# A change to a kernel

A Trainium2 kernel in raw Bass. Each change is traced through the code before it is run; then its result is given, and at the end why.

## The inputs

From the reference program:

~~~python
kernel_name = 'mk_vit_tower_postln_d2_tok_img768_r4_66b065'
~~~

The reference program's inputs, by name, type and shape:

~~~text
x: float32 [32, 3, 84, 84]
L0_tok_conv_w: float32 [192, 3, 16, 16]
L0_tok_conv_b: float32 [192]
L0_tok_pos_table: float32 [1024, 192]
L0_attn_Wq: float32 [192, 48]
L0_attn_Wkv: float32 [192, 384]
L0_attn_Wproj: float32 [192, 192]
L0_attn_bproj: float32 [192]
L0_ffn_Wg: float32 [192, 8]
L0_ffn_W1: float32 [8, 192, 768]
L0_ffn_b1: float32 [8, 768]
L0_ffn_W2: float32 [8, 768, 192]
L0_ffn_b2: float32 [8, 192]
L1_attn_Wq: float32 [192, 384]
L1_attn_Wk: float32 [192, 384]
L1_attn_Wv: float32 [192, 192]
L1_attn_lambda_p: float32 [12, 1, 1]
L1_attn_Wo: float32 [192, 192]
L1_attn_bo: float32 [192]
L1_ffn_Wg: float32 [8, 192]
L1_ffn_bg: float32 [8]
L1_ffn_Wqkv: float32 [576, 192]
L1_ffn_bqkv: float32 [576]
L1_ffn_Wproj: float32 [192, 192]
L1_ffn_bproj: float32 [192]
L1_ffn_A: float32 [8, 16, 192]
L1_ffn_ba: float32 [8, 16]
L1_ffn_Bm: float32 [8, 576, 16]
L1_ffn_bb: float32 [8, 576]
~~~

## The kernel

This version passes the check below. Parts that the changes do not touch are left out, as marked.

~~~python
from contextlib import ExitStack
import concourse.bass as bass
from concourse import mybir
F32 = mybir.dt.float32
F32R = mybir.dt.float32r
BF16 = mybir.dt.bfloat16
I32 = mybir.dt.int32
ALU = mybir.AluOpType
ACT = mybir.ActivationFunctionType
AX = mybir.AxisListType
B, CIN, IMG, PATCH = 32, 3, 84, 16
SIDE = 32
NB = IMG // PATCH
N = NB * NB
T = B * N
C = 192
CA, CB = 128, C - 128
KP = CIN * PATCH * PATCH
KCH = KP // 128
TT = (T + 127) // 128
TP = TT * 128
PAIRS = (TT + 1) // 2
IG = 4
G = B // IG
# ... lines 25 to 27 left out
E, HID = 8, 768
HC = HID // 128
TOPK = 2
PICKS = TOPK * TT
# ... lines 32 to 40 stand in the diff
KV = 2 * C
WC = 256
H1, D1 = 12, 16
# ... lines 44 to 46 left out
CONSTS = [("ident", 128), ("mask1", HQ), ("iota8", E)]
MOEC = [("tri", 128), ("every", 128), ("iota128", 128), ("ids", 3 * PICKS), ("thr", THR), ("before", (E + 1) * E), ("over", E),
        ("iota_blk", NBLK), ("spare_row", NBLK)]
EXACT = 3 * 128 + 3 * PICKS
# ... lines 51 to 55 left out
def rows(t):
    return min(128, T - 128 * t)
def view(ap, dims):
    return bass.AP(tensor=ap.tensor, offset=ap.offset, ap=[list(ap.ap[0])] + [list(d) for d in dims])
def build(nc, io):
    with ExitStack() as ctx:
        def sb(name, shape, dt=F32, scope=ctx):
            return scope.enter_context(nc.sbuf_tensor(name, shape, dt))
        def sem(name):
            return ctx.enter_context(nc.semaphore(name))
        ps = ctx.enter_context(nc.psum_tensor("ps", [128, 8, 512], F32))
        consts = sb("consts", [128, sum(w for _, w in CONSTS)])
        w0a, w0b = (sb(n, [r, sum(w for _, w in cols)]) for n, r, cols in (("w0a", 128, W0A), ("w0b", CB + 1, W0B)))
        w1a, w1b = (sb(n, [r, sum(w for _, w in cols)]) for n, r, cols in (("w1a", 128, W1A), ("w1b", 104, W1B)))
        def col(pack, cols, name, r0=0, r1=None):
# ... lines 71 to 76 left out
        ident = col(consts, CONSTS, "ident")
        head_mask1 = col(consts, CONSTS, "mask1")
        iota8 = col(consts, CONSTS, "iota8")
        moec = sb("moec", [128, sum(w for _, w in MOEC)])
        moec_h = sb("moec_h", [128, EXACT], BF16)
        tri, every, iota128, ids = (col(moec_h, MOEC[:4], n) for n in ("tri", "every", "iota128", "ids"))
        thresholds, before, over_base = (col(moec, MOEC, n) for n in ("thr", "before", "over"))
        iota_blk, spare_row = (col(moec, MOEC, n) for n in ("iota_blk", "spare_row"))
# ... lines 85 to 88 left out
        b2r = col(w0b, W0B, "b2", 0, E)
# ... lines 90 to 93 left out
        at_a, at_b = (sum(w for _, w in cols[:k]) for cols, k in ((W1A, 5), (W1B, 4)))
# ... lines 95 to 101 left out
        x_tok = sb("x_tok", [128, TT, C])
# ... lines 103 to 107 left out
        xa = sb("xa", [CA, TP])
        xb = sb("xb", [CB + 1, TP])
        xpa = sb("xpa", [CA, 32 * B])
        xpb = sb("xpb", [104, 32 * B])
        gate_w = sb("gate_w", [128, 8, G, E])
        gate_s = sb("gate_s", [128, 6, G])
        gates = sb("gates", [128, G, E])
        gatesT = sb("gatesT", [E, T])
        s0 = view(h_tok[:, 0, 0:1], [[16 * D0, 2], [D0, 16], [1, D0]])
        e0 = view(x_tok[:, 0, 0:1], [[16 * D0, 2], [D0, 16], [1, D0]])
        early = ExitStack()
        k0 = sb("k0", [128, G, H0, 32], scope=early)
        v0 = sb("v0", [128, 4, H0, IG, D0], scope=early)
        q0 = sb("q0", [128, 2, 2, B // 2, N], scope=early)
# ... lines 122 to 126 left out
        pat_lo = sb("pat_lo", [128, 2, CA + T], F32R, scope=early)
        early.close()
        late = ExitStack()
        v_bd = sb("v_bd", [128, B, 3, 64], scope=late)
        p1 = sb("p1", [128, 2, 3, HQ, 32], scope=late)
# ... lines 132 to 141 stand in the diff
        sb("beside_wqk", [128, 2336], scope=late)
        qT = sb("qT", [128, 3, 2, HALF + 8], scope=late)
# ... lines 144 to 151 stand in the diff
            pos = sb("pos", [128, 2, N], scope=first)
            wkv_hi = sb("wkv_hi", [128, 2, KV], F32R, scope=first)
            wkv_lo = sb("wkv_lo", [128, 2, KV], F32R, scope=first)
            warm = sb("warm", [128, 128], scope=first)
            x0_hi = sb("x0_hi", [CA, 32 * B], F32R, scope=first)
            x0_lo = sb("x0_lo", [CA, 32 * B], F32R, scope=first)
            x0_tail = sb("x0_tail", [128, 32 * B], F32R, scope=first)
        over_cmp = sb("over_cmp", [128, E * THR], scope=ffn)
        over_count = sb("over_count", [128, E], scope=ffn)
        over_part = sb("over_part", [128, E + 1, E], scope=ffn)
        over_at = sb("over_at", [128, E + 1], scope=ffn)
        over_to = sb("over_to", [128, E], scope=ffn)
        places = sb("places", [128, 2, TT, E], scope=ffn)
        picked = sb("picked", [128, TOPK, TT, E], scope=ffn)
        pick_at = sb("pick_at", [128, 2, PICKS], scope=ffn)
        pick_mask = sb("pick_mask", [128, TT, E], BF16, scope=ffn)
        slots = sb("slots", [128, 2, PICKS], I32, scope=ffn)
        slot_row = sb("slot_row", [128, PICKS], BF16, scope=ffn)
        in_row = sb("in_row", [128, PICKS, 128], BF16, scope=ffn)
        in_blk = sb("in_blk", [128, PICKS, NBLK], BF16, scope=ffn)
        blk_ids = sb("blk_ids", [128, PICKS, NBLK, 3], BF16, scope=ffn)
        found = sb("found", [128, NBLK, 3], scope=ffn)
        from_at = sb("from_at", [128, NBLK], scope=ffn)
        blk_cmp = sb("blk_cmp", [128, NDYN, E], scope=ffn)
        blk_sum = sb("blk_sum", [128, NDYN], scope=ffn)
        blk_expert = sb("blk_expert", [128, NDYN], I32, scope=ffn)
        unused = sb("unused", [128, NBLK], scope=ffn)
        from_row = sb("from_row", [128, NBLK], I32, scope=ffn)
# ... lines 180 to 189 stand in the diff
        x_lo = sb("x_lo", [CA, T], F32R)
        xt_hi = sb("xt_hi", [128, T], F32R)
        xt_lo = sb("xt_lo", [128, T], F32R)
        v_f = sb("v_f", [128, G, C])
        hw_tok = sb("hw_tok", [128, G, 128])
        p1T = sb("p1T", [128, 2, 3, 128])
        oa = sb("oa", [CA, T])
# ... lines 197 to 201 left out
        w_in = [sem(f"w_in{b}") for b in range(WBUF)]
        rows_out = sem("rows_out")
        gathered = [sem(f"gathered{b}") for b in range(XBUF)]
        scattered = [sem(f"scattered{b}") for b in range(YBUF)]
        y2_in = [sem(f"y2_in{p}") for p in range(PAIRS)]
        out_sent = sem("out_sent")
        pool_set = sem("pool_set")
        vbd_zero = sem("vbd_zero")
# ... lines 210 to 212 left out
        chunk_done, conv_done = sem("chunk_done"), sem("conv_done")
# ... lines 214 to 219 left out
        kv_ready = sem("kv_ready")
# ... lines 221 to 228 left out
        proj_ready = sem("proj_ready")
# ... lines 230 to 236 left out
        gT_ready, gT_done = sem("gT_ready"), sem("gT_done")
        gT_dve = sem("gT_dve")
        picks_ready, ranks_ready = sem("picks_ready"), sem("ranks_ready")
        onehot_ready, ids_ready = sem("onehot_ready"), sem("ids_ready")
        from_ready, to_ready, expert_ready = sem("from_ready"), sem("to_ready"), sem("expert_ready")
# ... lines 242 to 248 stand in the diff
        ch_act, ch_dve = sem("ch_act"), sem("ch_dve")
        v_ready, v_flat, v_placed = sem("v_ready"), sem("v_flat"), sem("v_placed")
        e_scaled = sem("e_scaled")
# ... lines 252 to 256 left out
        def wait(eng, s, value):
            if not isinstance(value, int) or value > 0:
                eng.wait_ge(s, value)
        X_BANK = [6, 7, 0, 1]
        TURN = {2: 0, 3: 1}
        def tok_bank(first, t):
            return ps[0:rows(t), first + t // 2, (t % 2) * C:(t % 2) * C + C]
        def spread(dst, src, j):
            whole = 512 // N
            cut = 512 - whole * N
            if j == 0:
                return [(view(dst[:, 0:1], [[32, whole], [1, N]]), view(src[:, 0:1], [[N, whole], [1, N]])),
                        (dst[:, 32 * whole:32 * whole + cut], src[:, whole * N:512])]
            rest = N - cut
            return [(dst[:, 32 * whole + cut:32 * whole + N], src[:, 0:rest]),
                    (view(dst[:, 32 * (whole + 1):32 * (whole + 1) + 1], [[32, B - whole - 1], [1, N]]),
                     view(src[:, rest:rest + 1], [[N, B - whole - 1], [1, N]]))]
        def dense(x):
            return x.rearrange("p (b n) -> p b n", n=N)
        def unpadded(x):
            return view(x[:, 0:1], [[32, B], [1, N]])
# ... lines 278 to 284 left out
        def images(x, n):
            return view(x[:, 32 * HALF_IMG * n:32 * HALF_IMG * n + 1], [[32, HALF_IMG], [1, N]])
        def tokens(x, n):
            return x[:, HALF * n:HALF * n + HALF].rearrange("p (b t) -> p b t", t=N)
        def adapter_out(g):
            return ps[:, HA_BANK[g], (128 + E) * (g % 3):(128 + E) * (g % 3) + 128 + E]
# ... lines 291 to 300 stand in the diff
            return (q0[rr, par, a, 8 * n:8 * n + 8, :],
                    view(ps[rr, 6 + n, N * par:N * par + 1], [[2 * N, 8], [1, N]]))
        def slotted(x, n):
            return view(x[:, 16 * B * n:16 * B * n + 1], [[32, B // 2], [1, N]])
        def dense_half(x, n):
            return view(x[:, HALF * n:HALF * n + 1], [[N, B // 2], [1, N]])
        def round_of(r):
            return ps[:, r, 0:16 * D0].rearrange("p (k e) -> p k e", e=D0)
        def keys0(g, r0, r1):
            return k0[r0:r1, g, :, 0:D0], ps[r0:r1, 4 + g % 2, 0:C].rearrange("p (h e) -> p h e", e=D0)
# ... lines 311 to 313 left out
        def reorder(h, half):
            pairs = []
            for rr in range(4):
# ... lines 317 to 321 left out
                pairs.append((view(dst, [[16 * N, 2], [2 * N, B // 4], [1, count]]),
                              view(src, [[512, 2], [2 * N, B // 4], [4, count]])))
# ... lines 324 to 331 left out
        def _(sp):
            def load(dst, src, s):
                sp.dma_start(dst, src).then_inc(s, 16)
                return 16
            for k in range(KCH):
                load(pat[:, k, :], io["pat"][128 * k:128 * k + 128, :], patch_in[k])
                if k == 1:
                    load(pos_t[:, :, :], io["pos_t"].rearrange("p (s n) -> p s n", s=2), pos_in)
            load(w0a[:, :], io["w0a"], w0_in)
            load(w0b[:, :], io["w0b"], w0_in)
# ... lines 342 to 362 stand in the diff
                e = sp.value_load(blk_expert[0:1, j - E:j - E + 1], min_val=0, max_val=E - 1)
                load_block(j, e)
            for b in range(YBUF):
                sp.wait_ge(scattered[b], 16 * len(range(b, NBLK, YBUF)))
            for p in range(PAIRS):
                t0, t1 = 2 * p, min(2 * p + 2, TT)
                n = rows(t0)
                for k in range(TOPK):
                    r0 = T * k + 128 * t0
                    load(y2[0:n, t0:t1, k, :], io["y_rows"][r0:r0 + n * (t1 - t0), :].rearrange("(t p) c -> p t c", p=n), y2_in[p])
            for t in range(TT):
                sp.wait_ge(x_ready, 3 * TT + t + 1)
                load(io["out"][128 * t:128 * t + rows(t), :], x_tok[0:rows(t), t, :], out_sent)
            sp.wait_ge(out_sent, 16 * TT)
        @block.gpsimd
        def _(pool):
            count = {}
            def fill(ap, value, s):
                pool.memset(ap, value).then_inc(s, 1)
                count[s] = count.get(s, 0) + 1
                pool.wait_ge(s, count[s])
            fill(xpb[:, :], 0.0, pool_set)
            fill(xpb[CB:CB + 1, :], 1.0, pool_set)
            fill(x0_hi[:, :].bitcast(F32), 0.0, pool_set)
            fill(x0_lo[:, :].bitcast(F32), 0.0, pool_set)
            fill(x0_tail[:, :].bitcast(F32), 0.0, pool_set)
            fill(k0[:, :, :, D0:32], 0.0, pool_set)
            fill(v0[:, :, :, :, :], 0.0, pool_set)
            fill(q0[:, :, :, :, :], 0.0, pool_set)
            fill(a0[:, :, :, :, :, D0:32], 0.0, pool_set)
            fill(o0[:, :], 1.0, pool_set)
            fill(xa[:, T:TP], 0.0, pool_set)
            fill(xb[0:CB, T:TP], 0.0, pool_set)
            fill(mv[:, :, :], 1.0, pool_set)
            fill(neg_half[:, :], -0.5, pool_set)
            fill(xb[CB:CB + 1, :], 1.0, pool_set)
# ... lines 399 to 412 left out
            for r in range(3):
                pool.wait_ge(inv_ready, r + 1)
                wait(pool, a0T_ready, r - 1)
# ... lines 416 to 420 left out
            def rsqrt(layer):
                for pair in range(PAIRS):
                    ts = slice(2 * pair, min(2 * pair + 2, TT))
                    pool.wait_ge(veps_ready, PAIRS * layer + pair + 1)
# ... lines 425 to 431 stand in the diff
            fill(ob[CB:CB + 1, :], 1.0, vbd_zero)
            fill(hwT[:, :], 0.0, vbd_zero)
            fill(lam[:, :, :, :], 1.0, vbd_zero)
            fill(xpa[:, :], 0.0, vbd_zero)
            fill(xpb[0:CB, :], 0.0, vbd_zero)
# ... lines 437 to 442 left out
            def gather(j):
                b = j % XBUF
                if j >= XBUF:
                    pool.wait_ge(xs_turned, j - XBUF + 1)
                pool.indirect_dma_start(xs[:, b, :], None, io["x_rows"], bass.IndirectOffsetOnAxis(from_row[:, j:j + 1], 0)).then_inc(gathered[b], 16)
            def scatter(j):
                b = j % YBUF
                pool.wait_ge(ys_done, j + 1)
                pool.indirect_dma_start(io["y_rows"], bass.IndirectOffsetOnAxis(to_row[:, j:j + 1], 0), ys[:, b, :], None).then_inc(scattered[b], 16)
            pool.wait_ge(rows_out, 16 * PAIRS)
            pool.wait_ge(from_ready, 1)
            for j in range(XBUF):
                gather(j)
            pool.wait_ge(to_ready, 1)
            for j in range(NBLK):
                if j + XBUF < NBLK:
                    gather(j + XBUF)
# ... lines 460 to 466 stand in the diff
            def low_parts(n):
                pool.wait_ge(x_cast, 3 * n + 1)
                if n == 0:
# ... lines 470 to 475 left out
            def place_values(call, n, first, last):
                pool.wait_ge(v_flat, 4 * call + 2 * n + 2)
                if call:
                    pool.wait_ge(o1_ready, G)
                pool.wait_ge(x_split, 2 * n + 2)
                for k in range(first, last):
                    i, h = k // HQ, k % HQ
                    src = view(v_f[32 * i:32 * i + 32, 4 * n, 16 * h:16 * h + 1], [[C, 4], [64, 3], [1, 16]])
                    dst = view(v_bd[32 * h:32 * h + 32, 4 * n * IG + i, 0, 16 * h:16 * h + 1], [[IG * C, 4], [64, 3], [1, 16]])
                    pool.tensor_copy(dst, src).then_inc(v_placed, 1)
                    pool.wait_ge(v_placed, 32 * call + 16 * n + k + 1)
            def add_sets(g):
# ... lines 488 to 491 left out
                pool.tensor_tensor(p1[:, g % 2, 0:2, :, 0:N], blk[:, :, 0], blk[:, :, 1], ALU.add)
                pool.tensor_tensor(p1[:, g % 2, 2, :, 0:N], blk[:, 0, 2], blk[:, 1, 2], ALU.add).then_inc(p1_ready, 1)
# ... lines 494 to 517 left out
        def _(pe):
            def keep_busy(bank, n, width=128):
                for _ in range(n):
                    pe.matmul(ps[:, bank, 0:width], ident, w1a[:, 0:width] if width > 128 else ident, start=True, stop=True)
            def to_channels(layer, first, tiles):
                for t in tiles:
# ... lines 524 to 535 left out
                    pe.transpose(ps[0:CB, first + 2 + t // 4, at:at + n], x_tok[0:n, t, CA:C], ident[0:n, 0:n]).then_inc(xT_ready, 1)
# ... lines 537 to 541 left out
            for k in range(KCH):
# ... lines 543 to 553 left out
                for n in range(2):
# ... lines 555 to 558 left out
                    if final:
                        mm.then_inc(conv_done, 1)
# ... lines 561 to 567 left out
            def keys_values(g):
# ... lines 569 to 584 left out
                pe.matmul(out, padded(x0_tail, g), wkv_lo[:, 1, :], start=False, stop=True).then_inc(kv_ready, 1)
# ... lines 586 to 594 left out
            def turn_a0(r):
# ... lines 596 to 599 left out
                pe.wait_ge(kv_act, G)
                pe.wait_ge(kv_dve, G)
                wait(pe, a0T_done, r - 1)
# ... lines 603 to 623 left out
            def project0(t):
# ... lines 625 to 628 left out
                mm.then_inc(proj_ready, 1)
# ... lines 630 to 660 left out
            def turn_pair(p):
                if p == 0:
                    keep_busy(1, 2)
                for t in range(2 * p, min(2 * p + 2, TT)):
                    n, at = rows(t), 128 * (t % 2)
                    pe.wait_ge(x_ready, t + 1)
                    pe.transpose(ps[:, X_BANK[p], at:at + n], x_tok[0:n, t, 0:CA], ident[0:n, 0:n])
                    mm = pe.transpose(ps[:, X_BANK[p], 256 + at:256 + at + n], x_tok[0:n, t, CB:C], ident[0:n, 0:n])
                mm.then_inc(x_turned, 1)
                if p < PAIRS - 1:
                    keep_busy(1, 2)
            def logits(p):
                pe.wait_ge(xab_done, p + 1)
                for t in range(2 * p, min(2 * p + 2, TT)):
                    cols = slice(128 * t, 128 * t + 128)
# ... lines 676 to 678 left out
            for p in range(PAIRS):
# ... lines 680 to 682 left out
            logits(PAIRS - 1).then_inc(logits_ready, 1)
            pe.wait_ge(wlate_in, 32)
            keep_busy(3, 3, 384)
            pe.wait_ge(moec_cast, 1)
            pe.wait_ge(picks_ready, 1)
            for t in range(TT - 1):
                pe.matmul(ps[:, 5, E * (t + 1):E * (TT + 1)].rearrange("p (t e) -> p t e", e=E), every, view(pick_mask[:, t, :], [[0, TT - t], [1, E]]),
                          start=(t == 0), stop=False, skip_group_check=True)
            pe.matmul(ps[:, 5, 0:E * (TT - 1)], tri, pick_mask[:, 0:TT - 1, :], start=False, stop=False, skip_group_check=True)
            n = rows(TT - 1)
            pe.matmul(ps[:, 5, E * (TT - 1):E * TT], tri[0:n, :], pick_mask[0:n, TT - 1, :], start=False, stop=False, skip_group_check=True)
            pe.matmul(ps[:, 5, E * TT:E * (TT + 1)], every[0:n, :], pick_mask[0:n, TT - 1, :], start=False, stop=True, skip_group_check=True).then_inc(ranks_ready, 1)
            pe.wait_ge(gates_ready, 1)
            for t in range(TT):
# ... lines 697 to 703 stand in the diff
                n = rows(i % TT)
                mm = pe.matmul(ps[:, 6, 0:3 * NBLK], in_row[0:n, i, :], blk_ids[0:n, i, :, :].rearrange("p b v -> p (b v)"), start=(i == 0), stop=(i == PICKS - 1))
            mm.then_inc(ids_ready, 1)
            keep_busy(3, 4, 384)
            def turn_rows(j):
                pe.wait_ge(gathered[j % XBUF], 16 * (j // XBUF + 1))
# ... lines 710 to 744 stand in the diff
            block_in(0)
            for j in range(NBLK):
                if j + 2 < NBLK:
                    turn_rows(j + 2)
# ... lines 749 to 756 stand in the diff
                    out = ps[:, V_BANKS[call][n][(g % 4) // 2], 256 * (g % 2):256 * (g % 2) + C]
                    x, w = terms[k]
                    mm = pe.matmul(out, padded(x, g), w, start=(k == 0 and g % 2 == 0), stop=(k == len(terms) - 1), skip_group_check=True)
                return mm
            def scores(call, g, slots):
                if g >= 2:
                    pe.wait_ge(s1_shifted, G * call + g - 1)
                for bank, slot, row, stack in slots:
                    for i in range(IG):
# ... lines 766 to 768 left out
                        mm = pe.matmul(ps[32 * i:32 * i + 32, 2 * (g % 2) + bank, 4 * N * slot:4 * N * slot + 4 * N],
                                       qT[row:row + 64, stack, g // 4, at:at + 32], keys, start=True, stop=True)
                mm.then_inc(s1_ready, 1)
            def turn(call, g):
                n = G * call + g
# ... lines 774 to 776 left out
                for b in range(3):
                    mm = pe.transpose(ps[:, 4, 128 * b:128 * b + 128], p1[:, g % 2, b, :, :], ident[:, :])
                mm.then_inc(p1T_ready, 1)
            def times_v(call, g):
                n = G * call + g
# ... lines 782 to 793 left out
            def project(call, t, wa, wb):
                pe.wait_ge(o1_done, G * call + last_group(t) + 1)
                if t >= 4 and t % 2 == 0:
                    pe.wait_ge(summed, PAIRS * (1 + call) + t // 2 - 1)
                cols = slice(128 * t, 128 * t + rows(t))
                out = ps[0:rows(t), PROJ_BANKS[t // 2], (t % 2) * C:(t % 2) * C + C]
                pe.matmul(out, oa[:, cols], wa, start=True, stop=False)
                pe.matmul(out, ob[:, cols], wb, start=False, stop=True).then_inc(proj_ready, 1)
            def late_steps(call, slots, wa, wb):
                for step in range(4, G + 3):
                    if step < G + 2:
                        keep_busy(2 * (step % 2), 1, 384)
                    if step < G:
# ... lines 807 to 809 left out
                    if step <= G + 1:
# ... lines 811 to 815 left out
                for t in range(TT):
                    if last_group(t) + 4 > G + 2:
                        project(call, t, wa, wb)
            to_channels(2, 4, range(4))
            pe.wait_ge(wlate_in, 32)
            pe.wait_ge(ch_act, 2)
# ... lines 822 to 828 stand in the diff
                at = (2 * C if kind == "k" else 0) + 128 * stack
                cols, tok = slice(at, at + 128), slice(n * HALF, n * HALF + HALF)
                out = ps[:, QK_BANKS[n][job], 0:HALF]
# ... lines 832 to 884 left out
            adapters(range(4, G)).then_inc(logits_ready, 1)
# ... lines 886 to 944 left out
        def _(act):
# ... lines 946 to 966 left out
            def tail_out(n):
                act.wait_ge(conv_done, n + 1)
# ... lines 969 to 975 left out
            def kv_out(g):
                act.wait_ge(kv_ready, g + 1)
# ... lines 978 to 987 left out
            def exp0(r):
                act.wait_ge(s0_shifted, r + 1)
                wait(act, a0_ready, r - 1)
# ... lines 991 to 1026 left out
            copy(moec_h[:, :], moec[:, 0:EXACT]).then_inc(moec_cast, 1)
            for p in range(PAIRS):
# ... lines 1029 to 1037 left out
            copy(wqk_hi[:, :], wqk1a).then_inc(wqk_cast, 1)
            copy(wqk_tail[0:CB, :], wqk1b).then_inc(wqk_cast, 1)
            act.wait_ge(gT_ready, 1)
            copy(gatesT[:, 0:512], ps[0:E, 0, 0:512])
# ... lines 1042 to 1051 stand in the diff
                if first == 4:
                    act.wait_ge(xT_ready, 4)
                else:
# ... lines 1055 to 1080 left out
            def exp_out(call, g):
                act.wait_ge(s1_shifted, G * call + g + 1)
# ... lines 1083 to 1086 left out
            def p1T_out(call, g):
                act.wait_ge(p1T_ready, G * call + g + 1)
                if g >= 2 or call:
                    act.wait_ge(o1_ready, G * call + g - 1)
                copy(p1T[:, g % 2, :, :], ps[:, 4, 0:384]).then_inc(p1T_done, 1)
            def o_out(call, g):
                act.wait_ge(o1_ready, G * call + g + 1)
# ... lines 1094 to 1170 left out
        def _(dve):
# ... lines 1172 to 1179 left out
            for k in range(KCH):
# ... lines 1181 to 1184 left out
                dve.tensor_tensor(lo[:, 0:CA], pat[:, k, 0:CA], hi[:, 0:CA].bitcast(F32), ALU.subtract).then_inc(pat_low, 1)
                dve.tensor_tensor(hi[:, C:WC], pat[:, k, CA:C], hi[:, CA:C].bitcast(F32), ALU.subtract).then_inc(pat_low, 1)
# ... lines 1187 to 1190 left out
                if k == 3:
                    dve.wait_ge(pos_in, 16)
                    for s, m in ((0, CA), (1, CB)):
                        dve.tensor_scalar(pos[0:m, s, :], pos_t[0:m, s, 0:N], pos_t[0:m, s, N:N + 1], None, ALU.add).then_inc(pos_ready, 1)
# ... lines 1195 to 1198 left out
            def x0_out(n):
# ... lines 1200 to 1202 left out
                dve.wait_ge(conv_done, n + 1)
                dve.tensor_tensor(dense0(xpa[:, tok]), dense0(ps[:, n, 0:HALF]), again(CA, 0), ALU.add).then_inc(x0_done, 1)
# ... lines 1205 to 1207 left out
                dve.tensor_tensor(dense0(xpb[0:CB, tok]), dense0(xpb[0:CB, tok]), again(CB, 1), ALU.add).then_inc(tail_summed, 1)
                dve.wait_ge(tail_summed, n + 1)
                dve.tensor_tensor(xpb[0:CB, tok], xpb[0:CB, tok], ps[0:CB, 2 + n, 0:HALF], ALU.add).then_inc(x0_done, 1)
# ... lines 1211 to 1240 left out
            def kv_out(g):
                dve.wait_ge(kv_ready, g + 1)
# ... lines 1243 to 1277 left out
            def stats_of(layer, pair, first, res):
                t0, t1 = 2 * pair, min(2 * pair + 2, TT)
# ... lines 1280 to 1289 left out
                elif layer == 0:
                    dve.wait_ge(proj_ready, t1)
                else:
                    dve.wait_ge(proj_ready, (layer - (layer > 1)) * TT + t1)
                    dve.tensor_tensor(h_tok[0:n, t0:t1, :], ps[0:n, first, 0:(t1 - t0) * C].rearrange("p (t c) -> p t c", c=C),
                                      res[0:n, t0:t1, :], ALU.add).then_inc(summed, 1)
                if layer:
                    dve.wait_ge(summed, PAIRS * (layer - 1) + pair + 1)
# ... lines 1298 to 1303 left out
                dve.tensor_scalar(veps[:, t0:t1], mv[:, t0:t1, 1], EPS, None, ALU.add).then_inc(veps_ready, 1)
            def normalized(layer, pair):
                dve.wait_ge(rstd_ready, PAIRS * layer + pair + 1)
# ... lines 1307 to 1318 left out
            def gating(n, factor, src):
# ... lines 1320 to 1342 left out
                if n == 0:
                    dve.tensor_tensor(pick_mask[:, :, :], W(3), W(4), ALU.add).then_inc(picks_ready, 1)
# ... lines 1345 to 1355 left out
            link(dve.tensor_tensor(over_cmp[:, :].rearrange("p (e m) -> p e m", m=THR), over(totals, THR), view(thresholds, [[0, E], [1, THR]]), ALU.is_gt))
            link(dve.tensor_reduce(over_count[:, :], over_cmp[:, :].rearrange("p (e m) -> p e m", m=THR), AX.X, ALU.add))
            link(dve.tensor_tensor(over_part[:, :, :], view(over_count[:, :], [[0, E + 1], [1, E]]), before.rearrange("p (i n) -> p i n", i=E + 1), ALU.mult))
            link(dve.tensor_reduce(over_at[:, :], over_part[:, :, :], AX.X, ALU.add))
            link(dve.scalar_tensor_tensor(over_to[:, :], over_at[:, 0:E], 128.0, over_base, ALU.mult, ALU.add))
            link(dve.scalar_tensor_tensor(places[:, 0], rank, 128.0, view(over_to[:, :], [[0, TT], [1, E]]), ALU.is_ge, ALU.mult))
            link(dve.tensor_tensor(places[:, 1], rank, places[:, 0], ALU.add))
            link(dve.tensor_tensor(picked[:, :, :, :], hot, view(places[:, 1, 0, 0:1], [[0, TOPK], [1, TT * E]]).rearrange("p k (t e) -> p k t e", e=E), ALU.mult))
            link(dve.tensor_reduce(pick_at[:, 0, :].rearrange("p (k t) -> p k t", k=TOPK), picked[:, :, :, :], AX.X, ALU.add))
            first_e = gate_s[:, 2:4, 0:TT]
            link(dve.scalar_tensor_tensor(slots[:, 0, :].rearrange("p (k t) -> p k t", k=TOPK), first_e, 128.0,
                                          pick_at[:, 0, :].rearrange("p (k t) -> p k t", k=TOPK), ALU.mult, ALU.add))
            link(dve.tensor_scalar(slots[:, 1, :], slots[:, 0, :], 7, None, ALU.arith_shift_right))
            link(dve.scalar_tensor_tensor(slot_row[:, :], slots[:, 1, :], -128.0, slots[:, 0, :], ALU.mult, ALU.add))
            link(dve.tensor_tensor(in_blk[:, :, :], over(slots[:, 1, :], NBLK), view(iota_blk, [[0, PICKS], [1, NBLK]]), ALU.is_equal))
            dve.tensor_tensor(blk_ids[:, :, :, :], over(in_blk[:, :, :], 3), view(ids, [[3, PICKS], [0, NBLK], [1, 3]]), ALU.mult)
            for k in range(TOPK):
                part = slice(TT * k, TT * k + TT)
                dve.tensor_tensor(in_row[:, part, :], over(slot_row[:, part], 128), view(iota128, [[0, TT], [1, 128]]), ALU.is_equal).then_inc(onehot_ready, 1)
            link(dve.tensor_tensor(picked[:, :, :, :], hot, view(gates[:, 0, 0:1], [[0, TOPK], [1, TT * E]]).rearrange("p k (t e) -> p k t e", e=E), ALU.mult))
            dve.tensor_reduce(pick_at[:, 1, :].rearrange("p (k t) -> p k t", k=TOPK), picked[:, :, :, :], AX.X, ALU.add)
            dve.wait_ge(ids_ready, 1)
            link(dve.tensor_copy(found[:, :, :], ps[:, 6, 0:3 * NBLK].rearrange("p (b v) -> p b v", v=3)))
            link(dve.scalar_tensor_tensor(from_at[:, :], found[:, :, 0], -1.0, found[:, :, 1], ALU.add, ALU.add))
            dve.tensor_scalar(from_row[:, :], from_at[:, :], 0.0, None, ALU.max).then_inc(from_ready, 1)
            link(dve.scalar_tensor_tensor(unused[:, :], found[:, :, 0], 0.0, spare_row, ALU.is_equal, ALU.mult))
            link(dve.tensor_tensor(unused[:, :], unused[:, :], found[:, :, 0], ALU.add))
            dve.scalar_tensor_tensor(to_row[:, :], unused[:, :], -1.0, found[:, :, 2], ALU.add, ALU.add).then_inc(to_ready, 1)
# ... lines 1384 to 1413 stand in the diff
                dve.tensor_tensor(k_bd[:, stack, :, n * HALF:n * HALF + HALF], view(src, [[0, HQ], [1, HALF]]),
                                  over(head_mask1[:, :], HALF), ALU.mult).then_inc(qk_dve, 1)
            dve.wait_ge(qk_ready, 1)
# ... lines 1417 to 1421 left out
            for out, in_ in spread(xpb[0:CB], ps[0:CB, 7, :], 1):
                ins = dve.tensor_copy(out, in_)
            ins.then_inc(ch_dve, 1)
# ... lines 1425 to 1431 stand in the diff
                def shift(g):
                    n = G * call + g
                    dve.wait_ge(s1_ready, n + 1)
                    first = 2 * (g % 2)
                    if two_sets:
                        parts = [(0, 24, view(ps[:, first, 0:1], [[512, 2], [N, 12], [1, N]]))]
                    else:
                        parts = [(0, 8, view(ps[:, first, 0:1], [[N, 8], [1, N]])), (8, 12, view(ps[:, first + 1, 0:1], [[N, 4], [1, N]]))]
# ... lines 1440 to 1450 left out
                def norm(g):
                    n = G * call + g
# ... lines 1453 to 1456 left out
                    link(dve.tensor_reduce(total, e, AX.X, ALU.add))
# ... lines 1458 to 1497 left out
def kernel(**inputs):
# ... lines 1499 to 1513 left out
    def pack(rows, cols, parts):
        out = np.zeros((rows, sum(w for _, w in cols)), np.float32)
        c = 0
        for name, width in cols:
            for r, v in parts[name]:
                out[r:r + v.shape[0], c:c + width] = v
            c += width
        return out
# ... lines 1522 to 1524 left out
    wp0[:, :D0] = a["L0_attn_Wproj"].reshape(2, 4, D0, C).transpose(1, 2, 0, 3)
    wp0[0, D0, 0] = a["L0_attn_bproj"]
    full = {
        "wkv0": a["L0_attn_Wkv"], "wq0": wq0.reshape(C, 128), "wg0": a["L0_ffn_Wg"],
        "wq1": stacked(a["L1_attn_Wq"]), "wk1": stacked(a["L1_attn_Wk"]), "wv1": a["L1_attn_Wv"],
        "wo1": a["L1_attn_Wo"], "wg2": a["L1_ffn_Wg"].T, "wa2": a["L1_ffn_A"].reshape(E * R, C).T,
        "wqkv": cut(a["L1_ffn_Wqkv"].T), "wp2": a["L1_ffn_Wproj"].T,
    }
    bias = {"wo1": a["L1_attn_bo"], "wg2": a["L1_ffn_bg"], "wa2": a["L1_ffn_ba"].reshape(-1),
            "wqkv": cut(a["L1_ffn_bqkv"]), "wp2": a["L1_ffn_bproj"]}
    top = {k: [(0, v[:CA])] for k, v in full.items()}
    low = {k: [(0, v[CA:])] + ([(CB, bias[k][None])] if k in bias else []) for k, v in full.items()}
    top["wp0"] = [(0, wp0.reshape(128, 2 * C))]
    top["lam"] = [(0, np.broadcast_to(a["L1_attn_lambda_p"].reshape(1, H1), (128, H1)))]
    top["wbm"] = [(0, cut(a["L1_ffn_Bm"].transpose(0, 2, 1).reshape(E * R, 3 * C)))]
    low["b2"] = [(0, a["L0_ffn_b2"])]
    low["wqkv"].append((96, cut(a["L1_ffn_bb"])))
    consts = {
        "ident": [(0, np.eye(128))],
        "mask1": [(0, row[:, None] % 64 // D1 == np.arange(HQ)[None, :])],
        "iota8": [(0, np.tile(np.arange(E) - E, (128, 1)))],
    }
    everywhere = lambda v: [(0, np.broadcast_to(np.asarray(v, np.float32).reshape(1, -1), (128, np.size(v))))]
    e_of, blk = np.arange(E), np.arange(NBLK)
    first_id = np.concatenate([T * k + 128 * np.arange(TT) for k in range(TOPK)])
    moec = {
        "tri": [(0, row[:, None] < row[None, :])], "every": [(0, np.ones((128, 128)))],
        "iota128": everywhere(row), "thr": everywhere(128 * np.arange(1, THR + 1)),
        "before": everywhere(e_of[None, :] < np.arange(E + 1)[:, None]),
        "over": everywhere(128 * (E - 1 - e_of)), "iota_blk": everywhere(blk - E),
        "ids": [(0, np.stack([np.broadcast_to(row[:, None] + 1, (128, PICKS)), np.broadcast_to(first_id % T, (128, PICKS)),
                              np.broadcast_to(first_id, (128, PICKS))], axis=-1).reshape(128, -1))],
# ... lines 1557 to 1564 stand in the diff
        pos_t[s, :m, :N], pos_t[s, :m, N] = pos.T[part], a["L0_tok_conv_b"][part]
    arrays = {
        "pat": np.concatenate([a["L0_tok_conv_w"].reshape(C, KP).T, x.transpose(1, 3, 5, 0, 2, 4).reshape(KP, T)], axis=1),
        "pos_t": pos_t.transpose(1, 0, 2).reshape(128, 2 * (N + 1)),
# ... lines 1569 to 1575 stand in the diff
    for name, v in arrays.items():
        feed[f"in_{name}"] = np.ascontiguousarray(v)
        io[name] = nc.dram_tensor(f"in_{name}", v.shape, F32, kind="ExternalInput").ap()
    io["x_rows"] = nc.dram_tensor("x_rows", (T, C), F32).ap()
    io["y_rows"] = nc.dram_tensor("y_rows", (TOPK * T + 128 * NBLK, C), F32).ap()
    io["out"] = nc.dram_tensor("out", (T, C), F32, kind="ExternalOutput").ap()
    build(nc, io)
    r = run(nc, [feed], core_ids=[0])
    return r.results[0]["out"].reshape(B, N, C)
~~~

## The check

Each version is built for the chip and then run in the instruction-level simulator with its race detector on. The run must end, and the outputs must be finite and agree with the reference within bounds. A version can fail by a data race, a semaphore race, a deadlock, NaN or inf, wrong values, a read of memory that it has not written, or a refusal by the build. The simulator fills memory that was never written with NaN and refuses most reads of bytes that still belong to an earlier tile. The race detector takes semaphore waits and drains, with what follows from them, as order. Queue order serves between TensorE's matmuls and transposes, except in the row-tile case below; on another engine it does not order a compute instruction's write after an earlier compute instruction's read, whatever the distance. It also counts as data races, when nothing orders them, two engines on one PSUM bank and 32-partition quadrant, reads included; two matmuls from different row tiles of one tiling mode into one bank and quadrant; and two Pool instructions in which different Q7 cores both read or both write the same 16 partitions, the cores being counted from each operand's start partition. A wait on an engine's compute instruction covers its earlier compute instructions. Most reads of SBUF or PSUM bytes last written under another tensor's name are refused, padding included.

## Change 1, to the kernel above

~~~diff
--- before.py
+++ after.py
@@ -32,9 +32,11 @@
 NBLK = (TOPK * T - E) // 128 + E
 NDYN = NBLK - E
 THR = (T - 1) // 128
-WBUF, XBUF, YBUF = 4, 4, 3
-TAILR = 80
-WCOLS = HID + HC * C
+WBUF, XBUF, YBUF = 7, 4, 3
+TAIL_AT, OUT_AT = HID, HID + HID // 2
+B1_AT = OUT_AT + HC * C
+WCOLS = B1_AT + 16
+HALF_HC = HC // 2
 H0, D0 = 8, 24
 HG0 = H0 // 2
 CH = HG0 * D0
@@ -132,10 +134,12 @@
         ob = sb("ob", [CB + 1, T], scope=late)
         hwT = sb("hwT", [128, 32 * B], scope=late)
         with ExitStack() as moe:
-            sb("below_wqk", [128, 2624], scope=moe)
+            w1t_low = sb("w1t_low", [128, 1, WCOLS], scope=moe)
+            sb("below_wqk", [128, 2624 - WCOLS], scope=moe)
             wqk_hi = sb("wqk_hi", [128, 4 * C], F32R, scope=moe)
             wqk_lo = sb("wqk_lo", [128, 4 * C], F32R, scope=moe)
             wqk_tail = sb("wqk_tail", [128, 4 * C], F32R, scope=moe)
+            w1t_mid = sb("w1t_mid", [128, 1, WCOLS], scope=moe)
         s1 = sb("s1", [128, 2, 24, N], scope=late)
         e1 = sb("e1", [128, 2, 24, N], scope=late)
         st1 = sb("st1", [128, 2, 4, 24], scope=late)
@@ -144,8 +148,7 @@
         late.close()
         sb("region_one", [128, 16120])
         ffn = ExitStack()
-        w1t = sb("w1t", [128, WBUF, WCOLS], scope=ffn)
-        w1u = sb("w1u", [TAILR, WBUF, HID], scope=ffn)
+        w1t = sb("w1t", [128, 4, WCOLS], scope=ffn)
         with ExitStack() as first:
             pat = sb("pat", [128, KCH, C + T], scope=first)
             pos_t = sb("pos_t", [128, 2, N + 1], scope=first)
@@ -180,10 +183,11 @@
         to_row = sb("to_row", [128, NBLK], I32, scope=ffn)
         xs = sb("xs", [128, XBUF, C], scope=ffn)
         xga = sb("xga", [CA, 2, 128], scope=ffn)
-        xgb = sb("xgb", [CB + 1, 2, 128], scope=ffn)
+        xgb = sb("xgb", [128, 2, 128], scope=ffn)
         hid = sb("hid", [128, 2, HID], scope=ffn)
         ys = sb("ys", [128, YBUF, C], scope=ffn)
         y2 = sb("y2", [128, TT, TOPK, C], scope=ffn)
+        w1t_top = sb("w1t_top", [128, 1, WCOLS], scope=ffn)
         ffn.close()
         k_bd = sb("k_bd", [128, 3, HQ, T])
         x_hi = sb("x_hi", [CA, T], F32R)
@@ -242,7 +246,8 @@
         moec_cast, x_turned, xab_done = sem("moec_cast"), sem("x_turned"), sem("xab_done")
         xs_turned, xg_done = sem("xs_turned"), sem("xg_done")
         z_ready, hid_done = sem("z_ready"), sem("hid_done")
-        y_ready, ys_done, b2_done = sem("y_ready"), sem("ys_done"), sem("b2_done")
+        y_ready, ys_done = sem("y_ready"), sem("ys_done")
+        b2_ready, b2_done = sem("b2_ready"), sem("b2_done")
         y2_half = sem("y2_half")
         wqk_cast, wqk_split = sem("wqk_cast"), sem("wqk_split")
         lam_ready = sem("lam_ready")
@@ -291,10 +296,12 @@
         def z_bank(j):
             return 2 * (j % 2)
         XT_BANK, Y_BANK = [4, 5], [6, 7]
-        B2_AFTER = {1 + p: p for p in range(PAIRS)}
-        def y_uses(j):
-            return j + sum(b < j for b in B2_AFTER)
-        Y_ENDS = {y_uses(j): (ys_done, j + 1) for j in range(NBLK)} | {y_uses(j) + 1: (b2_done, p + 1) for j, p in B2_AFTER.items()}
+        BIAS_BANK = [0, 1, 2, 7]
+        def weights(j):
+            b = j % WBUF
+            return w1t[:, b, :] if b < 4 else [w1t_mid, w1t_top, w1t_low][b - 4][:, 0, :]
+        def hidden_out(j, k):
+            return ps[:, z_bank(j) + k // HALF_HC, 128 * (k % HALF_HC):128 * (k % HALF_HC) + 128]
         def queries_out(quad, n):
             par, a = quad // 2, quad % 2
             rr = slice(32 * quad, 32 * quad + 32)
@@ -342,21 +349,24 @@
             load(consts[:, :], io["consts"], const_in)
             load(moec[:, :], io["moec"], moec_in)
             def load_block(j, e):
-                b = j % WBUF
                 if j >= WBUF:
-                    sp.wait_ge(y_ready, y_uses(j - WBUF) + 1)
-                load(w1t[:, b, :], io["wt"][e], w_in[b])
-                load(w1u[:, b, :], io["wu"][e], w_in[b])
-            for j in range(WBUF):
+                    sp.wait_ge(y_ready, j - WBUF + 1)
+                load(weights(j), io["wt"][e], w_in[j % WBUF])
+            for j in range(4):
                 load_block(j, j)
             load(w1a[:, :], io["w1a"], wlate_in)
             load(w1b[:, :], io["w1b"], wlate_in)
+            sp.wait_ge(conv_done, 2)
+            load_block(4, 4)
+            sp.wait_ge(kv_ready, G)
+            load_block(5, 5)
             for p in range(PAIRS):
                 t0, t1 = 2 * p, min(2 * p + 2, TT)
                 sp.wait_ge(x_ready, t1)
                 n = rows(t0)
                 load(io["x_rows"][128 * t0:128 * t0 + n * (t1 - t0), :].rearrange("(t p) c -> p t c", p=n), x_tok[0:n, t0:t1, :], rows_out)
-            for j in range(WBUF, E):
+            sp.wait_ge(proj_ready, TT)
+            for j in range(6, E):
                 load_block(j, j)
             sp.wait_ge(expert_ready, 1)
             for j in range(E, NBLK):
@@ -425,7 +435,6 @@
                     pool.tensor_tensor(rstd[:, ts], veps[:, ts], neg_half[:, ts], ALU.pow).then_inc(rstd_ready, 1)
                     pool.wait_ge(rstd_ready, PAIRS * layer + pair + 1)
             rsqrt(0)
-            fill(xgb[CB:CB + 1, :, :], 1.0, vbd_zero)
             pool.wait_ge(proj_ready, TT)
             fill(v_bd[:, :, :, :], 0.0, vbd_zero)
             fill(p1[:, :, :, :, N:32], 0.0, vbd_zero)
@@ -460,7 +469,7 @@
                 scatter(j)
                 if j == 3:
                     split_wqk()
-            pool.wait_ge(y_ready, y_uses(NBLK - 1) + 1)
+            pool.wait_ge(y_ready, NBLK)
             fill(qT[:, :, :, HALF:HALF + 8], 0.0, vbd_zero)
             fill(xt_lo[CB:128, :].bitcast(F32), 0.0, vbd_zero)
             rsqrt(1)
@@ -697,7 +706,15 @@
                 n = rows(t)
                 mm = pe.transpose(ps[0:E, t // 4, 128 * (t % 4):128 * (t % 4) + n], gates[0:n, t, :], ident[0:n, 0:n])
             mm.then_inc(gT_ready, 1)
-            keep_busy(3, 5, 384)
+            def bias_out(p):
+                for t in range(2 * p, min(2 * p + 2, TT)):
+                    mm = pe.matmul(ps[0:rows(t), BIAS_BANK[p], C * (t % 2):C * (t % 2) + C], gatesT[:, 128 * t:128 * t + rows(t)], b2r,
+                                   start=(t % 2 == 0), stop=True, skip_group_check=True)
+                mm.then_inc(b2_ready, 1)
+            keep_busy(3, 1, 384)
+            pe.wait_ge(gT_done, 1)
+            for p in range(PAIRS):
+                bias_out(p)
             for i in range(PICKS):
                 if i % TT == 0:
                     pe.wait_ge(onehot_ready, i // TT + 1)
@@ -710,35 +727,32 @@
                 wait(pe, xg_done, 2 * (j - 1))
                 bank = XT_BANK[j % 2]
                 pe.transpose(ps[:, bank, 0:128], xs[:, j % XBUF, 0:CA], ident)
-                pe.transpose(ps[0:CB, bank, 128:256], xs[:, j % XBUF, CA:C], ident).then_inc(xs_turned, 1)
+                twice = view(xs[:, j % XBUF, CA:CA + 1], [[0, 2], [1, CB]])
+                pe.transpose(ps[:, bank, 128:256], twice, ident).then_inc(xs_turned, 1)
             def block_in(j):
-                b = j % WBUF
+                w = weights(j)
                 pe.wait_ge(xg_done, 2 * (j + 1))
-                pe.wait_ge(w_in[b], 32 * (j // WBUF + 1))
-                if j == 0:
-                    pe.wait_ge(gT_done, 1)
+                pe.wait_ge(w_in[j % WBUF], 16 * (j // WBUF + 1))
+                if j < 2:
+                    pe.wait_ge(b2_done, PAIRS)
                 wait(pe, hid_done, j - 1)
                 for k in range(HC):
-                    out = ps[:, z_bank(j) + k // 4, 128 * (k % 4):128 * (k % 4) + 128]
-                    pe.matmul(out, w1t[:, b, 128 * k:128 * k + 128], xga[:, j % 2, :], start=True, stop=False)
-                    mm = pe.matmul(out, w1u[0:CB + 1, b, 128 * k:128 * k + 128], xgb[:, j % 2, :], start=False, stop=True)
+                    pe.matmul(hidden_out(j, k), w[:, 128 * k:128 * k + 128], xga[:, j % 2, :],
+                              start=(k % HALF_HC == 0), stop=False, skip_group_check=True)
+                for k in range(HALF_HC):
+                    tail = slice(TAIL_AT + 128 * k, TAIL_AT + 128 * k + 128)
+                    pe.matmul(hidden_out(j, k), w[0:CB, tail], xgb[0:CB, j % 2, :], start=False, stop=True, skip_group_check=True)
+                    mm = pe.matmul(hidden_out(j, HALF_HC + k), w[CB:128, tail], xgb[CB:128, j % 2, :], start=False, stop=True, skip_group_check=True)
                 mm.then_inc(z_ready, 1)
             def block_out(j):
-                b, use = j % WBUF, y_uses(j)
+                w = weights(j)
                 pe.wait_ge(hid_done, j + 1)
                 if j == 0:
                     pe.wait_ge(from_ready, 1)
-                if use >= 2:
-                    pe.wait_ge(*Y_ENDS[use - 2])
+                wait(pe, ys_done, j - 1)
                 for k in range(HC):
-                    mm = pe.matmul(ps[:, Y_BANK[use % 2], 0:C], hid[:, j % 2, 128 * k:128 * k + 128], w1t[:, b, HID + C * k:HID + C * k + C],
+                    mm = pe.matmul(ps[:, Y_BANK[j % 2], 0:C], hid[:, j % 2, 128 * k:128 * k + 128], w[:, OUT_AT + C * k:OUT_AT + C * k + C],
                                    start=(k == 0), stop=(k == HC - 1))
-                mm.then_inc(y_ready, 1)
-            def bias_out(p, use):
-                pe.wait_ge(*Y_ENDS[use - 2])
-                for t in range(2 * p, min(2 * p + 2, TT)):
-                    mm = pe.matmul(ps[0:rows(t), Y_BANK[use % 2], C * (t % 2):C * (t % 2) + C], gatesT[:, 128 * t:128 * t + rows(t)], b2r,
-                                   start=(t % 2 == 0), stop=True, skip_group_check=True)
                 mm.then_inc(y_ready, 1)
             turn_rows(0)
             turn_rows(1)
@@ -749,8 +763,6 @@
                 if j + 1 < NBLK:
                     block_in(j + 1)
                 block_out(j)
-                if j in B2_AFTER:
-                    bias_out(B2_AFTER[j], y_uses(j) + 1)
             keep_busy(2, 10, 384)
             def values(call, n, terms, k):
                 for g in range(4 * n, 4 * n + 4):
@@ -822,7 +834,7 @@
             first_v = [(xpa, wv1a), (xpb[0:CB + 1], wv1b)]
             values(0, 0, first_v, 0)
             values(0, 0, first_v, 1).then_inc(v_ready, 1)
-            pe.wait_ge(vbd_zero, 10)
+            pe.wait_ge(vbd_zero, 9)
             pe.wait_ge(wqk_split, 2)
             def split_job(n, job):
                 kind, stack = QK_ORDER[job]
@@ -1042,10 +1054,10 @@
             copy(gatesT[:, 512:T], ps[0:E, 1, 0:T - 512]).then_inc(gT_done, 1)
             for j in range(NBLK):
                 act.wait_ge(z_ready, j + 1)
-                if j >= 2:
-                    act.wait_ge(y_ready, y_uses(j - 2) + 1)
-                z = view(ps[:, z_bank(j), 0:1], [[1, HID]])
-                act.activation(hid[:, j % 2, :], z, ACT.Relu).then_inc(hid_done, 1)
+                wait(act, y_ready, j - 1)
+                for k in range(HC):
+                    ins = act.activation(hid[:, j % 2, 128 * k:128 * k + 128], hidden_out(j, k), ACT.Relu, bias=weights(j)[:, B1_AT + k:B1_AT + k + 1])
+                ins.then_inc(hid_done, 1)
             act.wait_ge(wlate_in, 32)
             act.activation(lam_exp[:, :], lam_raw[:, :], ACT.Exp).then_inc(lam_ready, 1)
             def channels_out_half(first, last):
@@ -1384,30 +1396,30 @@
             link(dve.tensor_tensor(blk_cmp[:, :, :], view(over_at[:, 1:E + 1], [[0, NDYN], [1, E]]), over(iota_blk[:, E:NBLK], E), ALU.is_le))
             link(dve.tensor_reduce(blk_sum[:, :], blk_cmp[:, :, :], AX.X, ALU.add))
             dve.tensor_scalar(blk_expert[:, :], blk_sum[:, :], float(E - 1), None, ALU.min).then_inc(expert_ready, 1)
-            dve.wait_ge(vbd_zero, 1)
+            def add_expert_biases(p):
+                t0, t1 = 2 * p, min(2 * p + 2, TT)
+                n = rows(t0)
+                dve.wait_ge(b2_ready, p + 1)
+                dve.tensor_tensor(x_tok[0:n, t0:t1, :], ps[0:n, BIAS_BANK[p], 0:(t1 - t0) * C].rearrange("p (t c) -> p t c", c=C),
+                                  x_tok[0:n, t0:t1, :], ALU.add).then_inc(b2_done, 1)
+            dve.wait_ge(rows_out, 16 * PAIRS)
+            for p in range(PAIRS):
+                add_expert_biases(p)
             def turned(j):
                 dve.wait_ge(xs_turned, j + 1)
                 wait(dve, z_ready, j - 1)
                 bank = XT_BANK[j % 2]
                 dve.tensor_copy(xga[:, j % 2, :], ps[:, bank, 0:128]).then_inc(xg_done, 1)
-                dve.tensor_copy(xgb[0:CB, j % 2, :], ps[0:CB, bank, 128:256]).then_inc(xg_done, 1)
+                dve.tensor_copy(xgb[:, j % 2, :], ps[:, bank, 128:256]).then_inc(xg_done, 1)
             turned(0)
             turned(1)
             for j in range(NBLK):
                 if j + 2 < NBLK:
                     turned(j + 2)
-                use = y_uses(j)
-                dve.wait_ge(y_ready, use + 1)
+                dve.wait_ge(y_ready, j + 1)
                 if j >= YBUF:
                     dve.wait_ge(scattered[j % YBUF], 16 * (j // YBUF))
-                dve.tensor_copy(ys[:, j % YBUF, :], ps[:, Y_BANK[use % 2], 0:C]).then_inc(ys_done, 1)
-                if j in B2_AFTER:
-                    p = B2_AFTER[j]
-                    t0, t1 = 2 * p, min(2 * p + 2, TT)
-                    n = rows(t0)
-                    dve.wait_ge(y_ready, use + 2)
-                    dve.tensor_tensor(x_tok[0:n, t0:t1, :], ps[0:n, Y_BANK[(use + 1) % 2], 0:(t1 - t0) * C].rearrange("p (t c) -> p t c", c=C),
-                                      x_tok[0:n, t0:t1, :], ALU.add).then_inc(b2_done, 1)
+                dve.tensor_copy(ys[:, j % YBUF, :], ps[:, Y_BANK[j % 2], 0:C]).then_inc(ys_done, 1)
             layernorm(1, [0, 1, 2, 3], x_tok)
             def keys_out(bank, stack, n):
                 src = ps[:, bank, 0:HALF]
@@ -1425,7 +1437,7 @@
             dve.wait_ge(qk_ready, 5)
             keys_out(QK_BANKS[0][4], 2, 0)
             dve.wait_ge(lam_ready, 1)
-            dve.wait_ge(vbd_zero, 9)
+            dve.wait_ge(vbd_zero, 5)
             for bank, slot, h in ((0, 1, 0), (1, 1, 4), (1, 2, 8)):
                 link(dve.tensor_scalar(lam[:, bank, slot, :], lam_exp[:, h:h + HQ], -1.0, None, ALU.mult))
             def attention(call, two_sets):
@@ -1557,8 +1569,10 @@
         "spare_row": [(0, TOPK * T + 1 + 128 * blk[None, :] + row[:, None])],
     }
     w1, w2 = a["L0_ffn_W1"], a["L0_ffn_W2"]
-    wt = np.concatenate([w1[:, :CA], w2.reshape(E, HC, 128, C).transpose(0, 2, 1, 3).reshape(E, 128, HC * C)], axis=2)
-    wu = np.concatenate([w1[:, CA:], a["L0_ffn_b1"][:, None], np.zeros((E, TAILR - CB - 1, HID), np.float32)], axis=1)
+    tails = w1[:, CA:].reshape(E, CB, 2, HID // 2).transpose(0, 2, 1, 3).reshape(E, 128, HID // 2)
+    b1 = a["L0_ffn_b1"].reshape(E, HC, 128).transpose(0, 2, 1)
+    wt = np.concatenate([w1[:, :CA], tails, w2.reshape(E, HC, 128, C).transpose(0, 2, 1, 3).reshape(E, 128, HC * C), b1,
+                         np.zeros((E, 128, WCOLS - B1_AT - HC), np.float32)], axis=2)
     pos_t = np.zeros((2, 128, N + 1), np.float32)
     for s, part in ((0, slice(0, CA)), (1, slice(CA, C))):
         m = part.stop - part.start
@@ -1569,7 +1583,7 @@
         "consts": pack(128, CONSTS, consts),
         "w0a": pack(128, W0A, top), "w0b": pack(CB + 1, W0B, low),
         "w1a": pack(128, W1A, top), "w1b": pack(104, W1B, low),
-        "moec": pack(128, MOEC, moec), "wt": wt, "wu": wu,
+        "moec": pack(128, MOEC, moec), "wt": wt,
     }
     nc = bacc.Bacc("TRN2", target_bir_lowering=False, num_devices=1)
     io, feed = {}, {}
~~~

### Trace

**Step 1. Hunks in order.**
- Constants: WBUF 4→7. HID=768, HC=6, C=192 give TAIL_AT=768, OUT_AT=1152, B1_AT=2304, WCOLS=2320, HALF_HC=3.
- Late scope: `w1t_low` below the wqk buffers, `w1t_mid` above them.
- ffn scope: `w1t` has four slots, `w1u` is gone, `xgb` has 128 partitions, `w1t_top` comes last.
- Semaphores: `b2_ready`, three more `w_in`.
- Helpers: BIAS_BANK, `weights`, `hidden_out`; `y_uses` and Y_ENDS go.
- SP: one load per block, waits on conv_done, kv_ready, proj_ready.
- Pool: `xgb` fill removed, final wait is y_ready NBLK.
- PE: `bias_out` moved early, doubled transpose, `block_in` in half-row tiles, plain `block_out`, vbd_zero 10→9.
- ACT: six biased Relus per block.
- DVE: bias adds before the blocks, full `xgb` copy, vbd_zero 9→5.
- Host: new `wt`, no `wu`.

**Step 2. Sizes.** IMG//PATCH=5, so N=25, T=800, TT=7, PAIRS=4, NBLK=20. `w1t` is 4·2320=9280 floats per partition against 7680+3072=10752 before. `first` sums to 5952+52+50+768+768+128+3072=10790. The later ffn temporaries up to `y2` sum to 8256, so `w1t_top` spans about 8256..10576 relative to the end of `w1t`. The peak is about 9280+10790=20070 against about 21542 before: space shrinks.

**Step 3. What lies under `w1t_top`?** In `first`, x0_hi is 7718..8742, x0_lo ..9766, x0_tail ..10790. Block 5 goes there after `sp.wait_ge(kv_ready, G)`. The last matmul of `keys_values` reads `padded(x0_tail, g)` and increments kv_ready, and a wait on it covers earlier PE reads. Whether the left-out queries read x0_hi later is not shown.

**Step 4. `w1t_low` and `w1t_mid`.** v_bd 6144, p1 768, ob 800, hwT 1024 put the moe base at 8736. low is 8736..11056; its filler keeps 2624 in all, so the wqk buffers do not move. mid is 13664..15984, inside the 16120 of `region_one`. In `early`, pat_lo is allocated last; block 4 waits conv_done 2, which follows the last patch matmul. Blocks 6 and 7 wait proj_ready TT, after layer 0's last projection. The exact early layout is left out. Later owners: qT starts at 8736+4928=13664, over mid; `fill(qT...)` follows `pool.wait_ge(y_ready, NBLK)`. s1 and e1 over low are written after s1_ready, long after block 13.

**Step 5. Tensors after `ffn.close()`.** They now meet other temporaries, since those moved down 1472. xt_lo at 12000..12800 meets relative 2720..3520: xs, xga, xgb and the start of hid. Can the Pool fill of xt_lo strike a live reader? y_ready 20 comes from the last `block_out`, after PE has waited on all gathers, xg_done and hid_done, so everything there has finished. xt_hi meets blk_expert and to_row; SP's value_load precedes its last load and w_in, and scatters precede y2_in and so layer 1's x_ready. v_f touches ys, p1T and oa touch y2; DVE finishes `layernorm(1, ...)` before `keys_out`, which scores need. Ordered.

**Step 6. SP queue.** Blocks 0..3 load at once, 4 and 5 after their waits, then x_rows, then 6 and 7. Load 7 has j>=WBUF and waits y_ready 1. Does block 0 need anything later on SP? It needs w_in[0] and rows_out, both issued earlier, and gathers, which Pool issues after rows_out. No cycle. Block 19 uses slot 5 and waits y_ready 13; its w_in target is 16·3=48, from loads 5, 12, 19. ACT's bias reads of a slot end before y_ready of that block, because `block_out` waits hid_done j+1. Each slot has one load in flight.

**Step 7. Bias order.** PE waits gT_done 1 before overwriting banks 0 and 1, which held the gate transposes. Bank 2's earlier users are partly left out; gates_ready already precedes this. Bank 7 held X_BANK[1], whose copy precedes logits through xab_done. DVE waits rows_out 64, then b2_ready p+1, and adds; so the x_tok DMA reads finish before the write. PE transposes of x_tok precede ids_ready, on which DVE has waited. Pair 3 has rows 32, start=True at t=6; odd t finds its bits cleared by the even one and overwrites. `block_in(0)` and `(1)` wait b2_done 4. Does `block_out(1)`, writing bank 7, run free? It follows block_in(1) in program order, so DVE's bank 7 read is over. DVE's chain up to there waits on ranks_ready, ids_ready, rows_out and b2_ready among others; none of these needs a later PE wait: no deadlock.

**Step 8. Doubled transpose.** `twice` is [[0,2],[1,64]], a 128-column operand over 128 partitions; output partitions 0..63 and 64..127 both hold tail channels. A 3-D input is already passed to transpose for p1. The zero step appears on a moving operand elsewhere; for this operand the Trainium skill gives no rule against it, and one step/count pair per dim encodes it.

**Step 9. Row tiles.** Tail matmuls use rows 0:64 into bank z and rows 64:128 into bank z+1. The Trainium skill's PSUM page forbids different row tiles in one bank at once. Block 0: row 0 → bank 0, row 64 → bank 1. Block 1: banks 2 and 3. Block 19: 2 and 3. A row tile never changes bank parity, so the two never share one. The K=128 matmuls are another tiling mode and keep queue order. start at k=0 and k=3 clears each bank once; k=1,2,4,5 overwrite, tails accumulate. 3·128=384 columns fit. z_ready on the last matmul covers all.

**Step 10. Values.** tails: w1[:, 128:] as (E,64,2,384)→(E,2,64,384): partition 64s+c holds hidden half s. Tail k of rows 0:64 is hidden 128k, of rows 64:128 is 384+128k, matching hidden_out(j,3+k). b1[p,k]=hidden 128k+p, the output's partition. Widths 768+384+1152+6+10=2320 match. Relu(z+b1) replaces the former ones-row; dropping the `xgb` fill loses nothing, as the copy writes all 128 partitions.

**Step 11. Reuse in the loop.** ACT at j waits y_ready j-1, so hid's j-2 reader is done. block_in waits hid_done j-1, freeing z banks. block_out waits ys_done j-1, freeing bank j%2. At j=0 and 1 these are skipped by `wait`. Block_out(0) into bank 6 waits from_ready, set after `found` is copied.

**Step 12. vbd_zero.** New counts: v_bd 1, p1 2, ob 3, hwT 4, lam 5, xpa 6, xpb 7, qT 8, xt_lo 9. DVE needs lam: 5. PE needs all: 9. DVE's xpb write follows rstd_ready of rsqrt(1), which Pool issues after these fills. A left-out wait with an old number cannot be excluded.

**Step 13. Weighing.** No printed line gives a fault. The riskiest new access is block 5's DMA over x0_hi, x0_lo and x0_tail, closed by `sp.wait_ge(kv_ready, G)` as far as printed; next is `w1t_mid` over the patch buffers, behind conv_done 2. The remaining doubt is the hidden early layout. The forecast is a pass.

Verdict before the run: it passes the check (chance of passing: 82 in 100).

### Result

The version was refused by the build.

~~~text
AssertionError: matmul: the stationary operand (lhsT) lowers to [[768, 128], [0, 2], [1, 64]], which must be a [K, M] pattern with exactly one free dimension (got 3 dims including the partition dim); slice or rearrange lhsT so its free dims merge (the compiler back end: "RHS AP can only have one free dimension")
  line 1596, in kernel: build(nc, io)
  line 526, in build: @block.tensor
  line 757, in _: turn_rows(0)
  line 731, in turn_rows: pe.transpose(ps[:, bank, 128:256], twice, ident).then_inc(xs_turned, 1)
~~~

## Trying a fix

The build refuses the second transpose of `turn_rows`. In a transpose the data is the stationary operand, and the one refused is `twice`: 768 is the row of `xs` (XBUF·C = 4·192), then come [0, 2] and [1, 64]. A zero step cannot merge with the unit step, so two free dims remain where one is allowed. Step 8 compared it with zero steps on moving operands and with p1, whose dims [32, 4] and [1, 32] merge. The change set this off with `twice = view(...)`. No other printed stationary operand has a zero step. A repair must still put channels 128..191 on partitions 0..63 and 64..127. `xs[:, j % XBUF, CB:C]` is 128 contiguous columns and puts them on 64..127; the old 64-column transpose then overwrites 0..63. Both forms are already used here.

~~~diff
--- before.py
+++ after.py
@@ -728,6 +728,6 @@
                 bank = XT_BANK[j % 2]
                 pe.transpose(ps[:, bank, 0:128], xs[:, j % XBUF, 0:CA], ident)
-                twice = view(xs[:, j % XBUF, CA:CA + 1], [[0, 2], [1, CB]])
-                pe.transpose(ps[:, bank, 128:256], twice, ident).then_inc(xs_turned, 1)
+                pe.transpose(ps[:, bank, 128:256], xs[:, j % XBUF, CB:C], ident)
+                pe.transpose(ps[0:CB, bank, 128:256], xs[:, j % XBUF, CA:C], ident).then_inc(xs_turned, 1)
             def block_in(j):
                 w = weights(j)
~~~

Each stationary operand now has one free dimension, so the refusal goes. The two overlapping writes come from one row tile and keep TensorE queue order; the increment stays on the last, so `xs_turned` counts and the full `xgb` copy are unchanged. No space or semaphore total moves. The build stopped at `turn_rows(0)`, so later lines and the whole run in the simulator are untested: the half-row tail matmuls, and the order of block 5's load over `x0_hi` if a left-out matmul reads it later. A pass is likely. Chance of passing: 80 in 100.

The patched version failed with a data race.

~~~text
RaceCondition: Single-core race (core 0)
WRITE(x_hi) without proper synchronization with prior op READ(pick_at) which is DVE instruction #256, but this WRITE is only synchronized with DVE instructions through #255.
Prior Instruction I-3715 : DVE TensorScalarPtr wait:S[y2_in3]>=32 out=[dt.float32@h_tok_set+1152:[[1344, 32], [1, 192]]] in=[dt.float32@y2_set+2304:[[2688, 32], [1, 192]], dt.float32@pick_at_set+20:[[28, 32], [1, 1]], dt.float32@x_tok_set+1152:[[1344, 32], [1, 192]]] op0=AluOpType.mult reverse0=False op1=AluOpType.add reverse1=False apply_transpose=False is_tensor_scalar_addr=False is_scalar_tensor_tensor=True is_tensor_tensor_scan=False negate_second_output=False  update:S[y2_half]++1
[cut]
~~~

### A second try, on top of the first

The first fault is gone: the build completes, and a race it hid now shows. The DVE read is pair 3's weighting: offset 20 of `pick_at` is set 1, tile 6. The message is cut and names no writer; likely it is the left-out cast of the first half of `x_hi`, which needs tiles 0 to 3 only. After `ffn.close()`, `k_bd` takes 9600 floats, so `x_hi` is 9600..10400 above the base of `w1t`. `pick_at` follows `w1t` and about 369 floats: formerly about 10752+369=11121, in the second half of `x_lo`; now about 9280+369=9649, in the first half of `x_hi`. Shrinking `w1t` and dropping `w1u` moved it. Step 5 missed this tensor. The same instructions read `y2`, so the repair allocates `pick_at` right after it, clear of `x_hi`, without a wait that delays the first half.

~~~diff
--- before.py
+++ after.py
@@ -167,5 +167,4 @@
         places = sb("places", [128, 2, TT, E], scope=ffn)
         picked = sb("picked", [128, TOPK, TT, E], scope=ffn)
-        pick_at = sb("pick_at", [128, 2, PICKS], scope=ffn)
         pick_mask = sb("pick_mask", [128, TT, E], BF16, scope=ffn)
         slots = sb("slots", [128, 2, PICKS], I32, scope=ffn)
@@ -188,4 +187,5 @@
         ys = sb("ys", [128, YBUF, C], scope=ffn)
         y2 = sb("y2", [128, TT, TOPK, C], scope=ffn)
+        pick_at = sb("pick_at", [128, 2, PICKS], scope=ffn)
         w1t_top = sb("w1t_top", [128, 1, WCOLS], scope=ffn)
         ffn.close()
~~~

`pick_at` lands at about 17508..17536, beyond `oa`, which ends at 16928. The temporaries between move down about 28 floats; `y2` becomes about 14820..17508, still above `v_f`, which ends at 14336. `w1t_top` and the peak stay. Its early writes now fall over `x0_hi`, long after layer 0. The risk is a left-out tensor after `oa`, or a left-out early write of `hw_tok` under `y2`. Neither is likely, so a pass is expected. Chance of passing: 76 in 100.

The patched version passed the check.

The check passes, so the one-dimension operands and the new place of `pick_at` are accepted together. The first patch alone removed the refusal and ended in the race; the move of `pick_at` was not tested alone, and the patched version was not run on a chip. It cures both faults, adds no wait, and gives up only the single doubled transpose. "Shrinking `w1t`" is wrong: `w1t` grew from 7680 to 9280; dropping `w1u`'s 3072 outweighed it. The cast named as writer remains a guess at left-out lines.

## Why change 1 failed

The first rule comes from the message: free dims of a stationary operand must merge into one. Merging around a run of 64 needs an outer step of 64, and here it is 0. Before the change the transpose took `xs[:, j % XBUF, CA:C]`, a single run.

The second rule is the check's: off TensorE, an engine's write to bytes that another tensor held must be ordered after the last accesses of the old tensor, by semaphore waits or drains and what follows from them. Here the new tensors are those allocated after `ffn.close()`. The weighting of pair 3 reads `pick_at` in `layernorm(1, ...)`, while the first half of the layer's operands needs only tiles 0 to 3. That this half is the racing write is inferred, since the message is cut and the lines that write `x_hi` are left out; the overlap and the late read of `pick_at` are shown. Before the change `pick_at` lay under about columns 721..748 of `x_lo`, outside the first half of 400.

On a chip. The build refuses this version, so no program exists and nothing reaches a chip.

The trace in hindsight. Step 8 went wrong. It wrote out `[[0,2],[1,64]]`, then closed on the absence of a rule and on "one step/count pair per dim encodes it". That the operand could be encoded was assumed to make it legal. It noticed that the other zero step sat on a moving operand, and passed over the difference. Asking whether each stationary operand's free dims merge would have singled out `twice`.

Step 5 moved the temporaries down by 1472 but compared only some of them with the later tensors. It left out `pick_at`, and it took `x_hi` and `x_lo` nowhere. The sum of the sizes in front of `pick_at`, 369 floats, would have placed it under the first half of `x_hi`, with a reader that runs as late as those of `y2`.

Step 13 repeated both omissions: it ranked DMA placement as the riskiest access. Its "No printed line gives a fault" was false, since the line that builds `twice` is printed, and so was its forecast of a pass.

To carry over. When a change gives a transpose or matmul a hand-built view as its stationary operand, check that the free dims merge into a single step and count. A zero-step repeat of a run longer than one element does not merge, and a view accepted as the moving operand is no precedent. When a change moves a group of buffers, place each one against the later tensors and find its last reader.
